# Expert-weight loading regrouped into two DMAs with a reordered turn, retimed pipeline hooks on the scalar engine, and a lighter end to the expert block

A Trainium2 kernel in raw Bass, reviewed for correctness before it was run.

## The reference

~~~python
import numpy as np
import jax
import jax.numpy as jnp
def _softmax(x, axis=-1):
    return jax.nn.softmax(x, axis=axis)
def _gelu(x):
    return jax.nn.gelu(x, approximate=True)
def _silu(x):
    return jax.nn.silu(x)
def _sigmoid(x):
    return jax.nn.sigmoid(x)
def _layernorm(x, axis=-1, eps=1e-05):
    m = jnp.mean(x, axis=axis, keepdims=True)
    v = jnp.var(x, axis=axis, keepdims=True)
    return (x - m) / jnp.sqrt(v + eps)
def _scatter_add(tgt, idx, src, axis=0):
    return tgt.at[idx].add(src)
def _segment_sum(src, seg, n):
    return jax.ops.segment_sum(src, seg, n)
kernel_name = 'mk_adaln_d1_jaxref_r8_8ff9f5'
def setup_inputs(seed: int=0):
    np.random.seed(seed)
    _w = jnp.asarray
    def _L0_attn_setup():
        import jax, jax.numpy as jnp
        import numpy as np
        EPS_RMS = 1e-06
        EPS_GN = 1e-05
        def rms_norm(x, w, eps=EPS_RMS):
            var = jnp.mean(x * x, axis=-1, keepdims=True)
            return w * (x * jax.lax.rsqrt(var + eps))
        key = jax.random.key(seed)
        B, T, D, H, LORA, F = (4, 256, 128, 16, 64, 512)
        dk = D // H
        ks = jax.random.split(key, 20)
        s = 0.02
        def n(k, shape, scale=s):
            return jax.random.normal(k, shape, dtype=jnp.float32) * scale
        return {'x': n(ks[0], (B, T, D), 1.0), 'ln1_w': jnp.ones((D,), jnp.float32), 'mu_r': jax.random.uniform(ks[1], (D,), jnp.float32), 'mu_k': jax.random.uniform(ks[2], (D,), jnp.float32), 'mu_v': jax.random.uniform(ks[3], (D,), jnp.float32), 'mu_w': jax.random.uniform(ks[4], (D,), jnp.float32), 'mu_g': jax.random.uniform(ks[5], (D,), jnp.float32), 'Wr': n(ks[6], (D, D)), 'Wk': n(ks[7], (D, D)), 'Wv': n(ks[8], (D, D)), 'Wg': n(ks[9], (D, D)), 'Wo': n(ks[10], (D, D)), 'w0': n(ks[11], (D,), 0.5), 'wA': n(ks[12], (D, LORA)), 'wB': n(ks[13], (LORA, D)), 'u': n(ks[14], (H, dk), 0.5), 'gn_w': jnp.ones((H, dk), jnp.float32), 'gn_b': jnp.zeros((H, dk), jnp.float32), 'ln2_w': jnp.ones((D,), jnp.float32), 'ffn_w1': n(ks[15], (D, F)), 'ffn_w2': n(ks[16], (F, D))}
    _L0_attn_in = _L0_attn_setup()
    def _L0_ffn_setup():
        import jax, jax.numpy as jnp
        import numpy as np
        TOP_K = 2
        EPS = 1e-09
        key = jax.random.key(seed)
        ks = jax.random.split(key, 6)
        B, T, D, H, E = (4, 256, 128, 256, 8)
        x = jax.random.normal(ks[0], (B, T, D), dtype=jnp.float32)
        Wg = jax.random.normal(ks[1], (E, D), dtype=jnp.float32) * 0.02
        W1 = jax.random.normal(ks[2], (E, 2 * H, D), dtype=jnp.float32) * 0.02
        b1 = jax.random.normal(ks[3], (E, 2 * H), dtype=jnp.float32) * 0.02
        Wo = jax.random.normal(ks[4], (D, H), dtype=jnp.float32) * 0.02
        bo = jax.random.normal(ks[5], (D,), dtype=jnp.float32) * 0.02
        return {'x': x, 'Wg': Wg, 'W1': W1, 'b1': b1, 'Wo': Wo, 'bo': bo}
    _L0_ffn_in = _L0_ffn_setup()
    _L0_c = _w((lambda *s: np.random.randn(*s).astype(np.float32) * 0.05)(8, 128))
    _L0_wmod = _w((lambda *s: np.random.randn(*s).astype(np.float32) * 0.05)(128, 6 * 128) * 128 ** (-0.5))
    _d = {'L0_attn_x': _L0_attn_in['x'], 'L0_attn_ln1_w': _L0_attn_in['ln1_w'], 'L0_attn_mu_r': _L0_attn_in['mu_r'], 'L0_attn_mu_k': _L0_attn_in['mu_k'], 'L0_attn_mu_v': _L0_attn_in['mu_v'], 'L0_attn_mu_w': _L0_attn_in['mu_w'], 'L0_attn_mu_g': _L0_attn_in['mu_g'], 'L0_attn_Wr': _L0_attn_in['Wr'], 'L0_attn_Wk': _L0_attn_in['Wk'], 'L0_attn_Wv': _L0_attn_in['Wv'], 'L0_attn_Wg': _L0_attn_in['Wg'], 'L0_attn_Wo': _L0_attn_in['Wo'], 'L0_attn_w0': _L0_attn_in['w0'], 'L0_attn_wA': _L0_attn_in['wA'], 'L0_attn_wB': _L0_attn_in['wB'], 'L0_attn_u': _L0_attn_in['u'], 'L0_attn_gn_w': _L0_attn_in['gn_w'], 'L0_attn_gn_b': _L0_attn_in['gn_b'], 'L0_attn_ln2_w': _L0_attn_in['ln2_w'], 'L0_attn_ffn_w1': _L0_attn_in['ffn_w1'], 'L0_attn_ffn_w2': _L0_attn_in['ffn_w2'], 'L0_ffn_Wg': _L0_ffn_in['Wg'], 'L0_ffn_W1': _L0_ffn_in['W1'], 'L0_ffn_b1': _L0_ffn_in['b1'], 'L0_ffn_Wo': _L0_ffn_in['Wo'], 'L0_ffn_bo': _L0_ffn_in['bo'], 'L0_c': _L0_c, 'L0_wmod': _L0_wmod}
    _x0 = _d['L0_attn_x']
    _d['L0_attn_x'] = jax.random.normal(jax.random.fold_in(jax.random.key(seed), 1), (8, 1024, 128), dtype=_x0.dtype)
    del _x0
    return _d
def reference(L0_attn_x, L0_attn_ln1_w, L0_attn_mu_r, L0_attn_mu_k, L0_attn_mu_v, L0_attn_mu_w, L0_attn_mu_g, L0_attn_Wr, L0_attn_Wk, L0_attn_Wv, L0_attn_Wg, L0_attn_Wo, L0_attn_w0, L0_attn_wA, L0_attn_wB, L0_attn_u, L0_attn_gn_w, L0_attn_gn_b, L0_attn_ln2_w, L0_attn_ffn_w1, L0_attn_ffn_w2, L0_ffn_Wg, L0_ffn_W1, L0_ffn_b1, L0_ffn_Wo, L0_ffn_bo, L0_c, L0_wmod):
    def _L0_attn_ref(x, ln1_w, mu_r, mu_k, mu_v, mu_w, mu_g, Wr, Wk, Wv, Wg, Wo, w0, wA, wB, u, gn_w, gn_b, ln2_w, ffn_w1, ffn_w2):
        import jax, jax.numpy as jnp
        import numpy as np
        EPS_RMS = 1e-06
        EPS_GN = 1e-05
        def rms_norm(x, w, eps=EPS_RMS):
            var = jnp.mean(x * x, axis=-1, keepdims=True)
            return w * (x * jax.lax.rsqrt(var + eps))
        B, T, D = x.shape
        H, dk = u.shape
        h = rms_norm(x, ln1_w)
        xx = jnp.pad(h[:, :-1], ((0, 0), (1, 0), (0, 0))) - h
        xr = h + xx * mu_r
        xk = h + xx * mu_k
        xv = h + xx * mu_v
        xw = h + xx * mu_w
        xg = h + xx * mu_g
        r = (xr @ Wr).reshape(B, T, H, dk)
        k = (xk @ Wk).reshape(B, T, H, dk)
        v = (xv @ Wv).reshape(B, T, H, dk)
        g = jax.nn.silu(xg @ Wg)
        w = w0 + jnp.tanh(xw @ wA) @ wB
        decay = jnp.exp(-jnp.exp(w)).reshape(B, T, H, dk)
        rT = jnp.moveaxis(r, 1, 0)
        kT = jnp.moveaxis(k, 1, 0)
        vT = jnp.moveaxis(v, 1, 0)
        dT = jnp.moveaxis(decay, 1, 0)
        def step(S, inps):
            rt, kt, vt, dt = inps
            kv = kt[..., :, None] * vt[..., None, :]
            o = jnp.einsum('bhk,bhkv->bhv', rt, S + u[None, :, :, None] * kv)
            S = dt[..., None] * S + kv
            return (S, o)
        S0 = jnp.zeros((B, H, dk, dk), x.dtype)
        _, oT = jax.lax.scan(step, S0, (rT, kT, vT, dT))
        o = jnp.moveaxis(oT, 0, 1)
        mean = jnp.mean(o, axis=-1, keepdims=True)
        var = jnp.var(o, axis=-1, keepdims=True)
        o = (o - mean) * jax.lax.rsqrt(var + EPS_GN) * gn_w + gn_b
        o = (o * g.reshape(B, T, H, dk)).reshape(B, T, D)
        x = x + o @ Wo
        h2 = rms_norm(x, ln2_w)
        x = x + jax.nn.gelu(h2 @ ffn_w1, approximate=False) @ ffn_w2
        return x
    def _L0_ffn_ref(x, Wg, W1, b1, Wo, bo):
        import jax, jax.numpy as jnp
        import numpy as np
        TOP_K = 2
        EPS = 1e-09
        E = Wg.shape[0]
        gate_logits = jnp.einsum('btd,ed->bte', x, Wg)
        gate_scores = jax.nn.softmax(gate_logits, axis=-1)
        topk_val, topk_idx = jax.lax.top_k(gate_scores, TOP_K)
        topk_val = topk_val / (topk_val.sum(axis=-1, keepdims=True) + EPS)
        comb = (jax.nn.one_hot(topk_idx, E, dtype=x.dtype) * topk_val[..., None]).sum(axis=-2)
        out = jnp.zeros_like(x)
        for e in range(E):
            h = jnp.einsum('btd,hd->bth', x, W1[e]) + b1[e]
            a, b = jnp.split(h, 2, axis=-1)
            g = a * jax.nn.sigmoid(b)
            eo = jnp.einsum('bth,dh->btd', g, Wo) + bo
            out = out + eo * comb[..., e:e + 1]
        return out
    x = L0_attn_x
    mod = (_silu(L0_c) @ L0_wmod).reshape(L0_c.shape[0], 6, 1, -1)
    sa, ca, ga, sb, cb, gb = (mod[:, 0], mod[:, 1], mod[:, 2], mod[:, 3], mod[:, 4], mod[:, 5])
    ga = (2 * (ga >= 0) - 1) * jnp.maximum(jnp.abs(ga), 0.25)
    gb = (2 * (gb >= 0) - 1) * jnp.maximum(jnp.abs(gb), 0.25)
    h = _layernorm(x, axis=-1) * (1 + ca) + sa
    x = x + ga * _L0_attn_ref(h, L0_attn_ln1_w, L0_attn_mu_r, L0_attn_mu_k, L0_attn_mu_v, L0_attn_mu_w, L0_attn_mu_g, L0_attn_Wr, L0_attn_Wk, L0_attn_Wv, L0_attn_Wg, L0_attn_Wo, L0_attn_w0, L0_attn_wA, L0_attn_wB, L0_attn_u, L0_attn_gn_w, L0_attn_gn_b, L0_attn_ln2_w, L0_attn_ffn_w1, L0_attn_ffn_w2)
    h = _layernorm(x, axis=-1) * (1 + cb) + sb
    x = x + gb * _L0_ffn_ref(h, L0_ffn_Wg, L0_ffn_W1, L0_ffn_b1, L0_ffn_Wo, L0_ffn_bo)
    return x
_drawn_inputs = setup_inputs
def setup_inputs(seed=0):
    import zlib
    import numpy as np
    out = dict(_drawn_inputs(seed))
    spreads = {'L0_attn_ln1_w': (1.0, 0.6),
     'L0_attn_gn_w': (1.0, 0.6),
     'L0_attn_gn_b': (0.0, 0.8),
     'L0_attn_ln2_w': (1.0, 0.6)}
    factors = {'L0_attn_mu_r': 8.0,
     'L0_attn_mu_k': 8.0,
     'L0_attn_mu_v': 8.0,
     'L0_attn_mu_w': 8.0,
     'L0_attn_mu_g': 8.0,
     'L0_attn_Wr': 8.0,
     'L0_attn_Wk': 8.0,
     'L0_attn_Wv': 8.0,
     'L0_attn_Wg': 8.0,
     'L0_attn_Wo': 8.0,
     'L0_attn_w0': 8.0,
     'L0_attn_wA': 8.0,
     'L0_attn_wB': 8.0,
     'L0_attn_u': 8.0,
     'L0_attn_ffn_w1': 4.154,
     'L0_attn_ffn_w2': 4.09,
     'L0_ffn_Wg': 8.0,
     'L0_ffn_W1': 8.0,
     'L0_ffn_b1': 64.0,
     'L0_ffn_Wo': 8.0,
     'L0_ffn_bo': 64.0}
    for name, (base, spread) in spreads.items():
        noise = np.random.default_rng([zlib.crc32(name.encode()), seed]).standard_normal(out[name].shape)
        drawn = base * np.exp(spread * noise) if base else spread * noise
        out[name] = jnp.asarray(drawn.astype(out[name].dtype))
    for name, factor in factors.items():
        out[name] = (out[name] * factor).astype(out[name].dtype)
    return out
~~~

## The kernel before

This version passed the check below.

Parts that the change does not touch are left out, as marked.

~~~python
from contextlib import ExitStack
import numpy as np
import concourse.bass as bass
from concourse import mybir
F32 = mybir.dt.float32
F32R = mybir.dt.float32r
I32 = mybir.dt.int32
ALU = mybir.AluOpType
ACT = mybir.ActivationFunctionType
AX_X = mybir.AxisListType.X
P = 128
EPS_LN = 1e-5
EPS_RMS = 1e-6
EPS_GN = 1e-5
EPS_TOPK = 1e-9
GATE_MIN = 0.25
SKEW = 1
ID, LOW, HIGH, BOTH, TAG = range(5)
GATE, TAGS, ROW = P, 2 * P, 2 * P + TAG
PACK = 1 << 12
WHOLE = float(3 << 22)
class Signals:
    def __init__(self, nc, block, names, lists):
        self.by_name = {n: nc.alloc_semaphore(f"{block}_{n}") for n in names}
        for n, k in lists.items():
            self.by_name[n] = [nc.alloc_semaphore(f"{block}_{n}{i}") for i in range(k)]
# ... lines 27 to 32 left out
class Router:
    PEAK, FIRST, SECOND, DEN, GAIN, NEXT, TOP, CODE, FLAG, GAP = range(10)
    TWO_FOUND, CHOSEN, TAGGED, PLACED, STEPS = 7, 14, 25, 27, 30
# ... lines 36 to 116 left out
class Table:
    SIZES, ENDS, DONE, NEXT_DONE, GAPS, BEFORE, STEPPED, FULL = range(8)
    EARLY_STEPS, LATE_STEPS = 14, 20
# ... lines 120 to 175 left out
    def step_back(self):
        self.did(self.chained().scalar_tensor_tensor(out=self.at[:, 2:3], in0=self.at[:, 2:3], scalar=-float(P), in1=self.at[:, 0:1], op0=ALU.add, op1=ALU.min))
        self.did(self.chained().tensor_tensor(self.at[:, 3:4], self.at[:, 0:1], self.at[:, 2:3], ALU.subtract))
def after(eng, sem, tile, step=1, k=1):
    value = tile * step + k
    if isinstance(value, int) and value <= 0:
        return
    eng.wait_ge(sem, value)
def build(nc, ins, out):
    x_in = ins["L0_attn_x"]
    B, T, D = x_in.shape
    H, DK = ins["L0_attn_u"].shape
    LORA = ins["L0_attn_wA"].shape[1]
    FF = ins["L0_attn_ffn_w1"].shape[1]
    E, H2, _ = ins["L0_ffn_W1"].shape
    HE = H2 // 2
    NT = 512
    NQ = NT // P
    TPB = T // NT
    TILES = B * TPB
    RG = 4 * NQ
    CLASSES, STRIDE = E * (E - 1) // 2, TILES * NT + P
    NF = FF // P
# ... lines 199 to 201 left out
    mods_dram = nc.dram_tensor("mods_scratch", (B, 6, D), F32, kind="Internal").ap()
    b1_dram = nc.dram_tensor("b1_scratch", (2, E * H2), F32, kind="Internal").ap()
    EARLY = TILES - 4
    pay_dram = nc.dram_tensor("tokens_scratch", (EARLY * NT, D), F32, kind="Internal").ap()
    sorted_dram = nc.dram_tensor("sorted_scratch", (CLASSES * STRIDE, ROW), F32, kind="Internal").ap()
# ... lines 207 to 210 left out
    with ExitStack() as keep:
        ident = keep.enter_context(nc.sbuf_tensor("ident", [P, P], F32))
        with nc.sbuf_tensor("h_all", [P, TILES, NQ, P], F32) as h_all:
            pass
        w_hi, w_lo = (keep.enter_context(nc.sbuf_tensor(n, [P, E, H2], F32R)) for n in ("w_hi", "w_lo"))
        assert 2 * E * H2 <= TILES * NT and H2 == NT
        logits = keep.enter_context(nc.sbuf_tensor("logits", [P, TILES * NQ, E], F32))
        expert_rank = keep.enter_context(nc.sbuf_tensor("expert_rank", [P, E], F32))
        out_w = keep.enter_context(nc.sbuf_tensor("out_w", [P, NH2, P], F32))
        tags = keep.enter_context(nc.sbuf_tensor("tags", [P, EARLY * NQ - RG, TAG], F32))
        state_rows = keep.enter_context(nc.sbuf_tensor("state_rows", [P, max(DK * (1 + T), 2 * RG * ROW)], F32))
        last_rows = state_rows[:, 0:2 * RG * ROW].rearrange("p (g c) -> p g c", c=ROW)
        dest = keep.enter_context(nc.sbuf_tensor("dest", [P, TILES * NQ], I32))
        below, ones = (keep.enter_context(nc.sbuf_tensor(n, [P, P], F32)) for n in ("below", "ones"))
        starts, codes, pair_steps = (keep.enter_context(nc.sbuf_tensor(n, [P, CLASSES], F32)) for n in ("starts", "codes", "pair_steps"))
        column = keep.enter_context(nc.sbuf_tensor("column", [P, 2], F32))
        row_table, pair_table = (keep.enter_context(nc.sbuf_tensor(n, [1, early_groups + late_groups], I32)) for n in ("row_table", "pair_table"))
        work, done = keep.enter_context(nc.sbuf_tensor("work", [P, 8, CLASSES], F32)), keep.enter_context(nc.sbuf_tensor("done", [P, 1 + CLASSES], F32))
        at = keep.enter_context(nc.sbuf_tensor("at", [P, 6], F32))
        hits, mask = (keep.enter_context(nc.sbuf_tensor(n, [P, RG, E], F32)) for n in ("hits", "mask"))
        sel, pos = (keep.enter_context(nc.sbuf_tensor(n, [P, RG, CLASSES], F32)) for n in ("sel", "pos"))
        tot, off, carry_on = (keep.enter_context(nc.sbuf_tensor(n, [P, CLASSES, 1 + RG], F32)) for n in ("tot", "off", "carry_on"))
        small, share = keep.enter_context(nc.sbuf_tensor("small", [P, 10, RG], F32)), keep.enter_context(nc.sbuf_tensor("share", [P, 2, RG], F32))
        with nc.sbuf_tensor("rs_prod", [P, 2, 4, NT], F32) as rs_prod:
            pass
        bias_all = keep.enter_context(nc.sbuf_tensor("bias_all", [P, E * H2], F32R))
# ... lines 237 to 244 left out
def attention_block(nc, ins, x_rows, mods_dram, pay_dram, sorted_dram, out_rows, b1_dram, ident, h_all, kept,
                    B, D, H, DK, LORA, NF, E, NT, NQ, TPB, TILES):
    LAST = TILES - 1
    ORDER = [0, 2, 4, 6, 1, 3, 5, 7]
    (ROW_LN1, ROW_MUR, ROW_MUK, ROW_MUV, ROW_MUW, ROW_MUG, ROW_W0, ROW_U, ROW_LN2, ROW_GNW, ROW_GNB) = range(11)
    NROWS = 11
    NMIX = ROW_MUG - ROW_MUR + 1
# ... lines 252 to 255 left out
    RG = hits.shape[1]
    CLASSES, STRIDE = sel.shape[2], TILES * NT + P
    H2 = w_hi.shape[2]
    BATCH = RG // NQ
    BATCHES, LISTED = TILES // BATCH, early // BATCH
# ... lines 261 to 263 left out
    ROUTE_LAG = BATCH + 7
    MIX_R, MIX_K, MIX_V, MIX_W, MIX_G = (row - ROW_MUR for row in (ROW_MUR, ROW_MUK, ROW_MUV, ROW_MUW, ROW_MUG))
    NOW, BEFORE = range(2)
    SPREADS, GATES = 4, 3
    B1_TILE = TILES - 10
    SA, A1, GA, SB, A2, GB = range(6)
    PITCH = state_rows.shape[1] // DK // 4 * 4
    assert PITCH >= SKEW + 1 + TPB * NT
    with ExitStack() as ctx:
        def sb(name, shape, dt=F32):
            return ctx.enter_context(nc.sbuf_tensor(name, shape, dt))
        def bank(name):
            return ctx.enter_context(nc.psum_tensor(name, [P, 512], F32))
# ... lines 277 to 336 left out
        key, decay = bank("key"), bank("decay")
        split_banks = ps_f + [ps_o, key, decay, ps_k2]
        SPLIT_BANKS = len(split_banks)
        w_full = gel + v_spread
        assert E <= len(w_full)
        s = Signals(nc, "attention", (
            "vectors_in weights_in more_in cond_in ident_zero ident_ready wpad_zero consts_ready route_consts "
            "cols_ps cols_ready selectors_part gate_ps gate_ready silu_ready cT_ps cT_ready "
            "mod_ps mod_copied mod_step mod_ready mod_stored first_mods_ps first_mods_ready setup_step weights_step mix_ready "
            "ln1_stats ln1_mv ln1_ve ln1_rstd xn1_ready h_scaled h_ready ssq1_ready rms1_ve rms1_rstd hn_ready "
            "hnT_ps hnT_ready hnlo_ready k_ps v_ps vT_ready "
            "lora_ps lora_ready w_ps expw_ready d_ready r_ps r_ready "
            "g_ps silu_set ruk_ready bonus_ps bonus_ready red_even red_odd "
            "o_ready cen_ps osq_ready var_ready sd_ready rsg_ready onorm_ready onT_ps wo_ready ogated_ready wo_ps x1_ready "
            "ssq3_ready rms2_ve rms2_rstd h2_ready h2T_ps h2T_ready h2lo_ready ffn2_ps y_ready y_gated x2_ready "
            "shift1_ready shift2_ready scan_ready rs_ready kv_ready ln2_stats ln2_mv ln2_ve ln2_rstd xn4_ready h3_scaled h3_ready h3T_ps h3T_ready logits_ps logits_ready "
            "small_ps small_ready expert_in expert_ps expert_hi expert_lo b1_ready b1_stored bias_in route_step exps_ready ranks_ps totals_ps totals_ready unlisted_ready blank_stored last_staged gates_in gates_spread last_listed tags_set out_w_in listed table_step table_ps").split(),
            {"early_in": 2, "late_in": 2, "x_loaded": 2, "xre_loaded": 2, "x2_stored": 2, "h3_stored": 2, "staged": 2, "listed": 2, "v_spread": SPREADS,
             "ffn1_ps": NF, "gelu_ready": NF})
        MAX_LAG = 11
        CONSTS, ROUTE_CONSTS = 6 + DK, 36
        BIAS_AT, CLEAR_AT = 5, 1
        TABLE_AT = early + ROUTE_LAG
        WEIGHTS_AT, FIRST_PRODUCT_AT, GATE_AT, FIRST_KEY_AT = 2, 1, 5, 1
        ROWS_AT, EXPERTS_AT = TILES + 5, TILES + 4
        GATES_AT = ROWS_AT + 1
        CH = NT // P
        VECTOR_EXPERTS = E
        def beside(t, tile, work, *args):
            if isinstance(t, int) and t == tile:
                work(*args)
        def run_pipeline(step, before):
            for it in range(TILES + MAX_LAG):
                if it in before:
                    before[it]()
                step(lambda lag: [(it - lag, (it - lag) % 2, (it - lag) // TPB)] if 0 <= it - lag <= LAST else [],
                     lambda lag: [((it - ROUTE_LAG - lag) // BATCH) for _ in range(1)
                                  if (it - ROUTE_LAG - lag) % BATCH == 0 and 0 <= (it - ROUTE_LAG - lag) // BATCH < BATCHES])
        def quarters(ap):
            return ap.rearrange("p (q d) -> p q d", q=NQ)
        def mod_row(which, batch):
            row = mods_early[:, batch % 2, which, :] if which < GA else mods_late[:, batch % 2, which - GA, :]
            return row.unsqueeze(1).broadcast_to([P, NQ, P])
        def await_row(eng, loaded, batch):
            if batch > 0:
                eng.wait_ge(loaded[batch % 2], 16 * ((batch + 1) // 2))
        block = ctx.enter_context(nc.Block(no_gpsimd_drain=True))
        @block.sync
        def _(sp):
            def load_tokens(t, p):
# ... lines 387 to 389 left out
            def load_late(b):
                sp.dma_start(mods_late[:, b % 2], mods_dram[b, GA:GB, :].unsqueeze(0).broadcast_to([P, 3, P])).then_inc(s["late_in"][b % 2], 16)
            sp.dma_start(c_rows, ins["L0_c"]).then_inc(s["cond_in"], 16)
            sp.dma_start(staged[:, 0:6, :].rearrange("p a d -> p (a d)"), ins["L0_wmod"]).then_inc(s["cond_in"], 16)
            for row, name in ((ROW_LN1, "ln1_w"), (ROW_MUR, "mu_r"), (ROW_MUK, "mu_k"), (ROW_MUV, "mu_v"),
                              (ROW_MUW, "mu_w"), (ROW_MUG, "mu_g"), (ROW_W0, "w0"), (ROW_LN2, "ln2_w")):
                sp.dma_start(rows[row:row + 1, :], ins["L0_attn_" + name].rearrange("(a d) -> a d", a=1)) \
                    .then_inc(s["vectors_in"], 16)
            sp.dma_start(rows[ROW_U:ROW_U + 1, :].rearrange("a (h k) -> a h k", h=H),
                         ins["L0_attn_u"].rearrange("(a h) k -> a h k", a=1)).then_inc(s["vectors_in"], 16)
            for i, name in enumerate(("gn_w", "gn_b")):
                sp.dma_start(gn_rows[i:i + 1, :].rearrange("a (h j) -> a h j", h=H),
                             ins["L0_attn_" + name].rearrange("(a h) j -> a h j", a=1)).then_inc(s["vectors_in"], 16)
            for tile in range(2):
                load_tokens(tile, tile)
            sp.wait_ge(s["wpad_zero"], 2)
            sp.dma_start(wa[:, 0:LORA], ins["L0_attn_wA"]).then_inc(s["weights_in"], 16)
            sp.wait_ge(s["mod_ps"], 2)
            for i, name in enumerate(("Wk", "Wv", "Wr", "Wg")):
                sp.dma_start(staged[:, i, :], ins["L0_attn_" + name]).then_inc(s["weights_in"], 16)
            sp.wait_ge(s["mod_ready"], 1)
            sp.dma_start(mods_dram, mod_rows).then_inc(s["mod_stored"], 16)
            sp.dma_start(w1_full, ins["L0_attn_ffn_w1"]).then_inc(s["weights_in"], 16)
            sp.dma_start(wb[0:LORA, :], ins["L0_attn_wB"]).then_inc(s["weights_in"], 16)
            sp.wait_ge(s["mod_stored"], 16)
            load_early(1)
            load_late(1)
            for j in range(DK):
                sp.dma_start(wo[j * H:(j + 1) * H, :],
                             ins["L0_attn_Wo"].rearrange("(h j) d -> j h d", j=DK)[j]).then_inc(s["more_in"], 16)
            sp.dma_start(w2[:], ins["L0_attn_ffn_w2"].rearrange("(c p) d -> p c d", p=P)).then_inc(s["more_in"], 16)
            sp.dma_start(gate_rows[:], ins["L0_ffn_Wg"]).then_inc(s["more_in"], 16)
            sp.dma_start(b1_raw, ins["L0_ffn_b1"]).then_inc(s["more_in"], 16)
            def store_blank():
                sp.wait_ge(s["unlisted_ready"], 2)
# ... lines 425 to 437 left out
            def spread_value(idx, t, p):
# ... lines 439 to 444 left out
                sp.dma_start(v_spread[idx % SPREADS][:], vT[p][j * H:(j + 1) * H, :].unsqueeze(1).broadcast_to([H, DK, NT])) \
                    .then_inc(s["v_spread"][idx % SPREADS], 16)
            def step(tile, batch):
                for t, p, b in tile(0):
                    if t >= 2:
# ... lines 450 to 532 left out
        def _(pool):
# ... lines 534 to 563 left out
            pool.memset(carry_on[:, :, 0:1], 0.0).then_inc(s["route_consts"], 1)
            pool.iota(tags[:, :, ID:ID + 1], [[P, early * NQ - RG]], base=0, channel_multiplier=1, allow_small_or_imprecise_dtypes=True).then_inc(s["route_consts"], 1)
            pool.iota(starts[:], [[STRIDE, CLASSES]], base=P, channel_multiplier=0, allow_small_or_imprecise_dtypes=True).then_inc(s["route_consts"], 1)
            pool.iota(column[:], [[1, 2]], base=0, channel_multiplier=1, allow_small_or_imprecise_dtypes=True).then_inc(s["route_consts"], 1)
            pool.memset(unlisted[:], 0.0).then_inc(s["unlisted_ready"], 1)
            pool.wait_ge(s["unlisted_ready"], 1)
# ... lines 570 to 593 left out
            def products(idx, p):
                pool.tensor_tensor(rs_prod[:, p, idx % 4], rT[p][:], state[idx][:, p * NT:(p + 1) * NT], ALU.mult).then_inc(s["rs_ready"], 1)
            def step(tile, batch):
                for t, p, b in tile(8):
                    after(pool, s["xn4_ready"], t)
# ... lines 599 to 714 left out
            def number_last():
                pool.wait_ge(s["rs_ready"], TILES * DK)
                pool.iota(last_rows[:, :, TAGS + ID:TAGS + ID + 1], [[P, 2 * RG]], base=(early * NQ - RG) * P, channel_multiplier=1, allow_small_or_imprecise_dtypes=True).then_inc(s["tags_set"], 1)
            run_pipeline(step, {})
            for k in range(2):
# ... lines 720 to 722 left out
        def _(act):
            act.wait_ge(s["cond_in"], 32)
            act.activation(c_act, c_rows, ACT.Silu).then_inc(s["silu_ready"], 1)
            act.wait_ge(s["cT_ps"], 1)
            act.activation(c_cols[:], ps_k1[:, 0:B], ACT.Copy).then_inc(s["cT_ready"], 1)
            for i in range(2):
                act.wait_ge(s["mod_ps"], i + 1)
                act.activation(mod_rows[:, 3 * i:3 * i + 3, :].rearrange("b a d -> b (a d)"), ps_f[i][0:B, 0:3 * P],
                               ACT.Copy).then_inc(s["mod_copied"], 1)
            act.wait_ge(s["cols_ps"], 1)
            act.activation(cols[:], ps_k2[:, 0:NROWS], ACT.Copy).then_inc(s["cols_ready"], 1)
            act.wait_ge(s["consts_ready"], CONSTS)
            act.wait_ge(s["first_mods_ps"], 1)
            act.activation(mods_early[:, 0], quarters(decay[:])[:, 0:2], ACT.Copy).then_inc(s["first_mods_ready"], 1)
            act.activation(mods_late[:, 0, 0:2], quarters(decay[:])[:, 2:4], ACT.Copy).then_inc(s["first_mods_ready"], 1)
            act.activation(mods_late[:, 0, 2], ps_m[:, 0:P], ACT.Copy).then_inc(s["first_mods_ready"], 1)
            def keep_gate():
                act.wait_ge(s["gate_ps"], 1)
                act.activation(gate_w[:], ps_m[:, 0:E], ACT.Copy).then_inc(s["gate_ready"], 1)
            def sum_squares(src, room, dst, done):
                for q in range(NQ):
# ... lines 744 to 749 left out
            def scale_rows(dst, src, scale, done):
                for q in range(NQ):
                    ins_ = act.activation(dst[:, q, :], src[:, q, :], ACT.Copy, scale=scale[:, q:q + 1])
                ins_.then_inc(done, 1)
            def step(tile, batch):
                for t, p, b in tile(2):
                    after(act, s["expw_ready"], t)
# ... lines 757 to 765 left out
                for t, p, b in tile(1):
                    after(act, s["hnT_ps"], t)
                    if p == 1:
                        act.activation(hnT_hi[1][:, 0:1], hnT_hi[0][:, NT:NT + 1], ACT.Copy)
                    act.activation(hnT_hi[p][:, 1:NT + 1], ps_f[0][:], ACT.Copy).then_inc(s["hnT_ready"], 1)
                for r in batch(1):
                    act.wait_ge(s["totals_ps"], r + 1)
# ... lines 773 to 791 left out
                for t, p, b in tile(1):
                    after(act, s["r_ps"], t)
                    act.activation(rT[p][:], ps_f[1][:], ACT.Copy).then_inc(s["r_ready"], 1)
                for t, p, b in tile(4):
                    after(act, s["x1_ready"], t)
                    sum_squares(h_all[:, t], h2, ssq3, s["ssq3_ready"])
                for t, p, b in tile(1):
                    after(act, s["v_ps"], t)
                    after(act, s["kv_ready"], t - 2, DK, DK)
                    act.activation(vT[p][:], ps_f[0][:], ACT.Copy).then_inc(s["vT_ready"], 1)
                for t, p, b in tile(5):
                    after(act, s["ffn1_ps"][3], t)
# ... lines 804 to 834 left out
                    act.activation(exp_w[:], ps_f[0][:], ACT.Exp, bias=cols[:, ROW_W0:ROW_W0 + 1]).then_inc(s["expw_ready"], 1)
                for r in batch(0):
                    act.wait_ge(s["route_step"], r * Router.STEPS + Router.TWO_FOUND)
                    lg = logits[:, r * RG:(r + 1) * RG, :].rearrange("p g e -> p (g e)")
                    act.activation(lg, lg, ACT.Exp)
                    act.activation(small[:, Router.GAIN, :], small[:, Router.SECOND, :], ACT.Exp).then_inc(s["exps_ready"], 1)
                for t, p, b in tile(7):
                    after(act, s["h3T_ps"], t)
                    act.activation(h3T[:], ps_m[:], ACT.Copy).then_inc(s["h3T_ready"], 1)
                    beside(t, LAST - 1, round_experts, 2, 6)
                    beside(t, LAST, round_experts, 7, E)
                for t, p, b in tile(4):
                    after(act, s["h2T_ps"], t)
                    act.activation(h2T_hi[:], ps_k2[:], ACT.Copy).then_inc(s["h2T_ready"], 1)
            def keep_small():
                act.wait_ge(s["small_ps"], 1)
                act.activation(out_w[:], ps_k1[:, 0:NH2 * P].rearrange("p (h d) -> p h d", h=NH2), ACT.Copy).then_inc(s["small_ready"], 1)
            def load_experts():
                w_dram = ins["L0_ffn_W1"].rearrange("e (c p) d -> e p c d", p=P)
                act.wait_ge(s["red_odd"], TILES)
                act.wait_ge(s["d_ready"], TILES)
                act.dma_start(out_w_rows, ins["L0_ffn_Wo"]).then_inc(s["out_w_in"], 16)
                for e in range(E):
                    act.dma_start(rs_prod[:, e // 4, e % 4].rearrange("p (c d) -> p c d", d=P), w_dram[e]).then_inc(s["expert_in"], 16)
            def spread_gates():
                act.wait_ge(s["gates_in"], 16 * 2 * BATCH // TPB)
                for i in range(2 * BATCH // TPB):
                    first = i * TPB * NQ
                    ins_ = act.activation(last_rows[:, first + 1:first + TPB * NQ, GATE:TAGS],
                                          last_rows[:, first:first + 1, GATE:TAGS].broadcast_to([P, TPB * NQ - 1, P]), ACT.Copy)
                ins_.then_inc(s["gates_spread"], 1)
            def round_experts(first, end):
                act.wait_ge(s["y_ready"], TILES)
                for e in range(first, end):
                    act.wait_ge(s["expert_ps"], e + 1)
                    act.activation(w_full[e][:], split_banks[e % SPLIT_BANKS][:], ACT.Copy)
                    act.activation(w_hi[:, e], split_banks[e % SPLIT_BANKS][:], ACT.Copy).then_inc(s["expert_hi"], 1)
            def split_bias():
                act.wait_ge(s["more_in"], 16 * (DK + 3))
                act.activation(b1_hi, b1_raw, ACT.Copy).then_inc(s["b1_ready"], 1)
                act.wait_ge(s["cols_ready"], 1)
                act.activation(wo_shift[:], wo[:], ACT.Copy, scale=cols[:, ROW_GNB:ROW_GNB + 1]).then_inc(s["wo_ready"], 1)
                act.wait_ge(s["wo_ready"], 1)
                act.activation(wo[:], wo[:], ACT.Copy, scale=cols[:, ROW_GNW:ROW_GNW + 1]).then_inc(s["wo_ready"], 1)
            run_pipeline(step, {FIRST_KEY_AT + 1: keep_gate, BIAS_AT - 2: split_bias, EXPERTS_AT: load_experts, GATES_AT: spread_gates})
            act.wait_ge(s["small_ready"], 1)
        @block.tensor
        def _(pe):
            pe.wait_ge(s["ident_ready"], 1)
            pe.wait_ge(s["silu_ready"], 1)
            pe.transpose(ps_k1[:, 0:B], c_act, ident[0:B, 0:B]).then_inc(s["cT_ps"], 1)
            pe.wait_ge(s["cT_ready"], 1)
            for i in range(2):
                pe.matmul(ps_f[i][0:B, 0:3 * P], c_cols[:], staged[:, 3 * i:3 * i + 3, :].rearrange("p a d -> p (a d)"),
                          start=True, stop=True).then_inc(s["mod_ps"], 1)
            pe.wait_ge(s["vectors_in"], 16 * NROWS)
            pe.transpose(ps_k2[:, 0:ROW_GNW], rows, ident[0:ROW_GNW, 0:ROW_GNW])
            pe.wait_ge(s["setup_step"], 2)
            pe.transpose(ps_k2[:, ROW_GNW:NROWS], gn_turned, ident[0:2, 0:2]).then_inc(s["cols_ps"], 1)
            pe.wait_ge(s["mod_ready"], 1)
            pe.wait_ge(s["consts_ready"], CONSTS)
            pe.matmul(decay[:], first_row, mod_rows[:, 0:4, :].rearrange("b a d -> b (a d)"), start=True, stop=True)
            pe.matmul(ps_m[:, 0:P], first_row, mod_rows[:, 4, :], start=True, stop=True).then_inc(s["first_mods_ps"], 1)
            pe.wait_ge(s["first_mods_ready"], 3)
            pe.wait_ge(s["mod_copied"], 2)
# ... lines 900 to 913 left out
            def reduce_heads(p, half, done):
                for quad in range(4):
                    mm = pe.matmul(ps_o[32 * quad:32 * quad + 32, :], reduce_w[:, half, :], rs_prod[:, p, quad],
                                   start=(half == 0), stop=(half == 1))
                mm.then_inc(done, 1)
            def ffn1(c):
                dst = ps_k2 if c % 2 == 0 else ps_m
                cs = slice(c * P, (c + 1) * P)
                pe.matmul(dst[:], w1_hi[:, cs], h2T_hi[:], start=True, stop=False)
                pe.matmul(dst[:], w1_hi[:, cs], h2T_lo[:], start=False, stop=False)
                pe.matmul(dst[:], w1_lo[:, cs], h2T_hi[:], start=False, stop=True).then_inc(s["ffn1_ps"][c], 1)
            def mixed(dst, m, p, done):
                for a, cols_of in ((NOW, slice(1, NT + 1)), (BEFORE, slice(0, NT))):
# ... lines 927 to 930 left out
            def project(dst, w, src, done):
                pe.matmul(dst[:], w[:], src[:], start=True, stop=True).then_inc(done, 1)
            def step(tile, batch):
                for t, p, b in tile(3):
                    after(pe, s["rs_ready"], t, DK, 4)
# ... lines 936 to 988 left out
                for r in batch(1):
                    pe.wait_ge(s["logits_ready"], min((r + 1) * BATCH + 1, TILES))
                    pe.wait_ge(s["route_step"], r * Router.STEPS + Router.CHOSEN)
                    pe.matmul(ps_m[:, 0:RG * CLASSES], ones[:], sel[:].rearrange("p g e -> p (g e)"), start=True, stop=True).then_inc(s["totals_ps"], 1)
                for t, p, b in tile(5):
                    after(pe, s["h2T_ready"], t)
# ... lines 995 to 999 left out
                for t, p, b in tile(4):
# ... lines 1001 to 1003 left out
                    for q in range(NQ):
                        pe.matmul(ps_k1[:, q * P:(q + 1) * P], gate[t % GATES][:, q * P:(q + 1) * P], wo_shift[:], start=True, stop=False)
                        mm = pe.matmul(ps_k1[:, q * P:(q + 1) * P], o_gated[:, q * P:(q + 1) * P], wo[:], start=False, stop=True)
                    mm.then_inc(s["wo_ps"], 1)
                for t, p, b in tile(5):
# ... lines 1009 to 1027 left out
                for t, p, b in tile(3):
                    after(pe, s["o_ready"], t)
                    for q in range(NQ):
                        mm = pe.matmul(ps_k1[:, q * P:(q + 1) * P], o_sum[:, q * P:(q + 1) * P], center_w[:], start=True, stop=True)
                    mm.then_inc(s["cen_ps"], 1)
                for t, p, b in tile(1):
                    after(pe, s["hnT_ready"], t)
                    after(pe, s["hnlo_ready"], t)
                    after(pe, s["r_ready"], t)
                    mixed(ps_f[1], MIX_W, p, s["lora_ps"])
                for r in batch(1):
                    pe.wait_ge(s["totals_ready"], r + 1)
                    after(pe, s["gelu_ready"][3], min(r * BATCH + ROUTE_LAG - 4, LAST))
                    pe.matmul(ps_m[:, 0:RG * CLASSES], below[:], sel[:].rearrange("p g e -> p (g e)"), start=True, stop=True).then_inc(s["ranks_ps"], 1)
            def turn_small():
                pe.wait_ge(s["x1_ready"], TILES)
                pe.wait_ge(s["out_w_in"], 16)
                for h in range(NH2):
                    mm = pe.transpose(ps_k1[:, h * P:(h + 1) * P], out_w_rows[:, h * P:(h + 1) * P], ident[:])
                mm.then_inc(s["small_ps"], 1)
            def turn_experts(first, end):
                pe.wait_ge(s["expert_in"], 16 * E)
                for e in range(first, end):
                    if split_banks[e % SPLIT_BANKS] is ps_k2:
                        pe.wait_ge(s["y_ready"], TILES)
                    if e >= SPLIT_BANKS:
                        pe.wait_ge(s["expert_hi"], e - SPLIT_BANKS + 1)
                    for c in range(CH):
                        mm = pe.transpose(split_banks[e % SPLIT_BANKS][:, c * P:(c + 1) * P], rs_prod[:, e // 4, e % 4, c * P:(c + 1) * P], ident[:])
                    mm.then_inc(s["expert_ps"], 1)
            run_pipeline(step, {FIRST_PRODUCT_AT: await_weights, GATE_AT: await_gate})
            pe.wait_ge(s["logits_ready"], TILES)
            pe.wait_ge(s["table_step"], Table.EARLY_STEPS + Table.LATE_STEPS)
            for i, c in enumerate((0, 1, 4, 3)):
                pe.transpose(ps_m[0:1, i * P:(i + 1) * P], at[:, c:c + 1], ident[:])
            pe.matmul(ps_k1[:, 0:P], at[:, 5:6].broadcast_to([P, P]), ident[:], start=True, stop=True).then_inc(s["table_ps"], 1)
        @block.vector
        def _(dve):
            dve.wait_ge(s["ident_ready"], 1)
            dve.wait_ge(s["consts_ready"], CONSTS)
# ... lines 1068 to 1094 left out
            def prepare_weights():
# ... lines 1096 to 1116 left out
                dve.tensor_tensor(w1_lo[:], w1_full, w1_hi[:].bitcast(F32), ALU.subtract).then_inc(s["setup_step"], 1)
            def split_bias():
                dve.wait_ge(s["b1_ready"], 1)
                dve.tensor_tensor(b1_lo, b1_raw, b1_hi.bitcast(F32), ALU.subtract).then_inc(s["b1_ready"], 1)
# ... lines 1121 to 1130 left out
            def scan(idx, p):
                first = 0.0 if p == 0 else state[idx][:, NT:NT + 1]
                dve.tensor_tensor_scan(state[idx][:, 1 + p * NT:1 + (p + 1) * NT], decay[:], kv[idx % 2][:], first, ALU.mult, ALU.add) \
                    .then_inc(s["scan_ready"], 1)
            def step(tile, batch):
                for t, p, b in tile(1):
                    after(dve, s["ln1_stats"], t)
# ... lines 1138 to 1374 left out
            def experts_rest():
                for e in range(VECTOR_EXPERTS):
                    dve.wait_ge(s["expert_hi"], e + 1)
                    dve.wait_ge(s["x2_ready"], E + e + 1)
                    dve.tensor_tensor(w_lo[:, e], w_full[e][:], w_hi[:, e].bitcast(F32), ALU.subtract).then_inc(s["expert_lo"], 1)
            run_pipeline(step, {WEIGHTS_AT: prepare_weights, BIAS_AT: split_bias, TABLE_AT: early_table})
            late_table()
# ... lines 1382 to 1388 left out
def expert_block(nc, ins, out_rows, sorted_dram, ident, kept,
                 B, D, E, HE, NH2, NT, NQ, TPB, TILES):
    (w_hi, w_lo, out_w, logits, expert_rank, tags, state_rows, last_rows, dest, below, ones, starts, codes, pair_steps, column, row_table, pair_table,
     work, done, at, hits, mask, sel, pos, tot, off, carry_on, small, share, rs_prod, bias_all, early_groups, late_groups, early) = kept
    left_out = work[:].rearrange("p a e -> p (a e)")[:, 0:late_groups]
    H2 = 2 * HE
    RG = hits.shape[1]
    CLASSES, STRIDE = sel.shape[2], TILES * NT + P
    GROUPS = early_groups + late_groups
    PAIRS, EARLY_PAIRS = (GROUPS + 1) // 2, early_groups // 2
    LOADS, RESULTS = 6, 4
    LATE_BATCH = early * NQ
    with ExitStack() as ctx:
        def sb(name, shape, dt=F32):
            return ctx.enter_context(nc.sbuf_tensor(name, shape, dt))
        def bank(name):
            return ctx.enter_context(nc.psum_tensor(name, [P, 512], F32))
# ... lines 1406 to 1412 left out
        gT = [sb(f"gT{i}", [P, NH2, 2 * P]) for i in range(2)]
        index = [sb(f"index{i}", [P, 2], I32) for i in range(RESULTS)]
        res = [sb(f"res{i}", [P, 2, P]) for i in range(RESULTS)]
        ps_t = [bank(f"ps_t{i}") for i in range(2)]
        ps_a, ps_b = ([bank(f"ps_{n}{i}") for i in range(2)] for n in ("a", "b"))
        ps_n, ps_y = bank("ps_n"), bank("ps_y")
        s = Signals(nc, "experts", (
            "small_in parts_set xT_ps xT_hi_ready xT_lo_ready a_ps b_ps sig_a_ready sig_b_ready half_ready glu_a glu_b glu_ready "
            "gT_ps gT_ready y_ps biased res_ready listed").split(),
            {"x_in": LOADS, "stored": RESULTS})
        def members(k):
            return min(2, GROUPS - 2 * k)
        def count_to(k, ring):
            return sum(members(j) for j in range(k % ring, k + 1, ring))
        def slot(j):
            return 2 * (j // 2 % LOADS) + j % 2
        def share_of(j, which):
            return xg[:, slot(j), TAGS + which:TAGS + which + 1]
        block = ctx.enter_context(nc.Block())
        @block.sync
        def _(sp):
            def load_group(j):
                k = j // 2
                if k >= LOADS and j % 2 == 0:
                    sp.wait_ge(s["stored"][(k - LOADS) % RESULTS], 16 * count_to(k - LOADS, RESULTS))
                row = sp.value_load(row_table[0:1, j:j + 1], min_val=0, max_val=CLASSES * STRIDE - P)
                sp.dma_start(xg[:, slot(j), :], sorted_dram[bass.ds(row, P), :]).then_inc(s["x_in"][k % LOADS], 16)
            for j in range(2 * LOADS):
                load_group(j)
                if j == 1:
                    sp.dma_start(out_b[:], ins["L0_ffn_bo"].unsqueeze(0).broadcast_to([P, P])).then_inc(s["small_in"], 16)
            for j in range(2 * LOADS, GROUPS):
                if j == early_groups:
                    sp.wait_ge(s["listed"], 16 * RG)
                load_group(j)
        @block.tensor
        def _(pe):
            def turn(k):
# ... lines 1451 to 1457 left out
            def expert(dst, first, k, i, done_):
                cols_of = slice(i * P, (i + 1) * P)
                w_first, w_rest, bias = (w[:, bass.ds(first, H2)] for w in (w_hi[:].rearrange("p e h -> p (e h)"), w_lo[:].rearrange("p e h -> p (e h)"), bias_all))
                pe.matmul(dst[:], parts[:], bias, start=True, stop=False)
                pe.matmul(dst[:], xT_hi[k % 2][:, cols_of], w_first, start=False, stop=False)
                pe.matmul(dst[:], xT_hi[k % 2][:, cols_of], w_rest, start=False, stop=False)
                pe.matmul(dst[:], xT_lo[k % 2][:, cols_of], w_first, start=False, stop=True).then_inc(done_, 1)
            def group(k, i):
                j = 2 * k + i
# ... lines 1467 to 1506 left out
        def _(act):
            def round_pair(k):
                n = members(k)
                act.wait_ge(s["xT_ps"], k + 1)
                if k >= 2:
                    act.wait_ge(s["b_ps"], 2 * (k - 1))
                act.activation(xT_hi[k % 2][:, 0:n * P], ps_t[k % 2][:, 0:n * P], ACT.Copy).then_inc(s["xT_hi_ready"], 1)
            def gates(j):
                act.wait_ge(s["a_ps"], j + 1)
# ... lines 1516 to 1520 left out
            def keep_glu(k):
                n = members(k)
                act.wait_ge(s["gT_ps"], k + 1)
                if k >= 2:
                    act.wait_ge(s["y_ps"], k - 1)
                act.activation(gT[k % 2][:, :, 0:n * P], ps_n[:].rearrange("p (h c) -> p h c", h=NH2)[:, :, 0:n * P], ACT.Copy).then_inc(s["gT_ready"], 1)
            round_pair(0)
            for k in range(PAIRS):
# ... lines 1529 to 1624 left out
_INS = ["L0_attn_x", "L0_attn_ln1_w", "L0_attn_mu_r", "L0_attn_mu_k", "L0_attn_mu_v", "L0_attn_mu_w", "L0_attn_mu_g",
# ... lines 1626 to 1628 left out
def kernel(**inputs):
# ... lines 1630 to 1633 left out
    for name in _INS:
        a = np.ascontiguousarray(inputs[name])
        arrays[f"in_{name}"] = a
        args[name] = nc.dram_tensor(f"in_{name}", a.shape, mybir.dt.from_np(a.dtype), kind="ExternalInput").ap()
    shape = inputs["L0_attn_x"].shape
    out = nc.dram_tensor("out_0", shape, F32, kind="ExternalOutput").ap()
# ... lines 1640 to 1643 left out
~~~

## The change

The change cuts work at the end of the attention pipeline. The eight per-expert loads of `L0_ffn_W1` become two DMAs with long contiguous runs: each partition takes four adjacent rows of every expert. The resulting row order is undone when the scalar engine copies the transposed blocks out of PSUM. The loads start one iteration earlier, the scalar engine's list of hooks becomes shorter, and the expert block ends without the GpSimd drain.

~~~diff
--- before.py
+++ after.py
@@ -357,10 +357,9 @@
         CONSTS, ROUTE_CONSTS = 6 + DK, 36
         BIAS_AT, CLEAR_AT = 5, 1
         TABLE_AT = early + ROUTE_LAG
         WEIGHTS_AT, FIRST_PRODUCT_AT, GATE_AT, FIRST_KEY_AT = 2, 1, 5, 1
-        ROWS_AT, EXPERTS_AT = TILES + 5, TILES + 4
-        GATES_AT = ROWS_AT + 1
+        ROWS_AT, EXPERTS_AT = TILES + 5, TILES + 3
         CH = NT // P
         VECTOR_EXPERTS = E
         def beside(t, tile, work, *args):
             if isinstance(t, int) and t == tile:
@@ -849,14 +848,14 @@
             def keep_small():
                 act.wait_ge(s["small_ps"], 1)
                 act.activation(out_w[:], ps_k1[:, 0:NH2 * P].rearrange("p (h d) -> p h d", h=NH2), ACT.Copy).then_inc(s["small_ready"], 1)
             def load_experts():
-                w_dram = ins["L0_ffn_W1"].rearrange("e (c p) d -> e p c d", p=P)
+                w_dram = ins["L0_ffn_W1"].rearrange("e (p c) d -> p e (c d)", c=CH)
                 act.wait_ge(s["red_odd"], TILES)
                 act.wait_ge(s["d_ready"], TILES)
                 act.dma_start(out_w_rows, ins["L0_ffn_Wo"]).then_inc(s["out_w_in"], 16)
-                for e in range(E):
-                    act.dma_start(rs_prod[:, e // 4, e % 4].rearrange("p (c d) -> p c d", d=P), w_dram[e]).then_inc(s["expert_in"], 16)
+                for i in range(2):
+                    act.dma_start(rs_prod[:, i], w_dram[:, i * E // 2:(i + 1) * E // 2]).then_inc(s["expert_in"], 16)
             def spread_gates():
                 act.wait_ge(s["gates_in"], 16 * 2 * BATCH // TPB)
                 for i in range(2 * BATCH // TPB):
                     first = i * TPB * NQ
@@ -866,18 +865,19 @@
             def round_experts(first, end):
                 act.wait_ge(s["y_ready"], TILES)
                 for e in range(first, end):
                     act.wait_ge(s["expert_ps"], e + 1)
-                    act.activation(w_full[e][:], split_banks[e % SPLIT_BANKS][:], ACT.Copy)
-                    act.activation(w_hi[:, e], split_banks[e % SPLIT_BANKS][:], ACT.Copy).then_inc(s["expert_hi"], 1)
+                    turned = split_banks[e % SPLIT_BANKS][:].rearrange("q (c p) -> q p c", c=CH)
+                    act.activation(w_full[e][:].rearrange("q (p c) -> q p c", c=CH), turned, ACT.Copy)
+                    act.activation(w_hi[:, e].rearrange("q (p c) -> q p c", c=CH), turned, ACT.Copy).then_inc(s["expert_hi"], 1)
             def split_bias():
                 act.wait_ge(s["more_in"], 16 * (DK + 3))
                 act.activation(b1_hi, b1_raw, ACT.Copy).then_inc(s["b1_ready"], 1)
                 act.wait_ge(s["cols_ready"], 1)
                 act.activation(wo_shift[:], wo[:], ACT.Copy, scale=cols[:, ROW_GNB:ROW_GNB + 1]).then_inc(s["wo_ready"], 1)
                 act.wait_ge(s["wo_ready"], 1)
                 act.activation(wo[:], wo[:], ACT.Copy, scale=cols[:, ROW_GNW:ROW_GNW + 1]).then_inc(s["wo_ready"], 1)
-            run_pipeline(step, {FIRST_KEY_AT + 1: keep_gate, BIAS_AT - 2: split_bias, EXPERTS_AT: load_experts, GATES_AT: spread_gates})
+            run_pipeline(step, {FIRST_KEY_AT + 1: keep_gate, BIAS_AT - 2: split_bias, EXPERTS_AT: load_experts})
             act.wait_ge(s["small_ready"], 1)
         @block.tensor
         def _(pe):
             pe.wait_ge(s["ident_ready"], 1)
@@ -1045,9 +1045,9 @@
                 for h in range(NH2):
                     mm = pe.transpose(ps_k1[:, h * P:(h + 1) * P], out_w_rows[:, h * P:(h + 1) * P], ident[:])
                 mm.then_inc(s["small_ps"], 1)
             def turn_experts(first, end):
-                pe.wait_ge(s["expert_in"], 16 * E)
+                pe.wait_ge(s["expert_in"], 16 * 2)
                 for e in range(first, end):
                     if split_banks[e % SPLIT_BANKS] is ps_k2:
                         pe.wait_ge(s["y_ready"], TILES)
                     if e >= SPLIT_BANKS:
@@ -1427,9 +1427,9 @@
         def slot(j):
             return 2 * (j // 2 % LOADS) + j % 2
         def share_of(j, which):
             return xg[:, slot(j), TAGS + which:TAGS + which + 1]
-        block = ctx.enter_context(nc.Block())
+        block = ctx.enter_context(nc.Block(no_gpsimd_drain=True))
         @block.sync
         def _(sp):
             def load_group(j):
                 k = j // 2
~~~

## The check

The check is the build for the chip, then a run in the instruction-level simulator with its race detector on. The run must end, and the outputs must be finite and agree with the reference within bounds. The ways it can end:

A. it passes
B. a data race: two accesses to the same memory (SBUF, PSUM or DRAM) that nothing orders, a PSUM bank conflict among them
C. a semaphore race: a wait that different increments can meet, or an increment or clear that is not ordered with a wait and can change what the wait sees
D. deadlock or hang: instructions wait on each other for ever, whether the build finds the cycle, the simulator stops, or the run times out
E. NaN or inf turns up in an output or on the way
F. wrong values: finite, but they differ from the reference by more than the check allows
G. a read of memory that was never written or still holds another tile's data, or an access out of bounds
H. the build refuses the kernel: no space, an operand or instruction that the hardware rules do not allow, or a check of the builder such as low-precision accumulation
I. the chip stops the program with an error

## The review, before the run

Sizes: TILES = 16, NT = 512, NQ = 4, RG = 16, BATCH = 4, TPB = 2, E = 8, CH = 4, LAST = 15. `run_pipeline` runs 27 iterations (0 to 26).

**Expert load, layout.** `rearrange("e (p c) d -> p e (c d)", c=CH)` puts row 4p+c of expert e at partition p, columns c·128+d. The slices are `0:4` and `4:8`, each [128, 4, 512], which matches `rs_prod[:, i]`. `turn_experts` still reads `rs_prod[:, e // 4, e % 4, c*P:(c+1)*P]`, so PSUM column c·128+p holds row 4p+c. `turned` views that as (p, c), and the destination view `"q (p c) -> q p c"` writes column 4p+c. The hidden-unit order is therefore natural again in both `w_full` and `w_hi`. Safe. The strided PSUM read costs only time.

**`expert_in`.** Two DMAs of 16 make 32, and the visible wait is `16 * 2`. The Trainium skill's page "DMA: Bandwidth & Descriptors" says only the full count means that all data has landed, and this wait asks for the full count of both. Safe.

**`EXPERTS_AT` = 19 instead of 20.** `load_experts` still waits for `red_odd` and `d_ready` at TILES. The lag-3 reductions of tile 15 belong to PE iteration 18, so the scalar engine can block at the start of iteration 19 without a cycle. Those reductions also order the loads after the readers of `rs_prod`. `out_w_rows` has a hidden allocation. Its guard is unchanged, but the scalar engine's iteration-19 waits no longer precede the DMA, which leaves a small race risk.

**`no_gpsimd_drain=True` in the expert block.** The attention block already uses it. The `stored` semaphores account for the output writes, although the final waits are hidden. Small risk.

**Spreading the gates, the place that deserves the least trust.** The old scalar hook list ended in `GATES_AT: spread_gates`, with `GATES_AT` = 22, well inside the 27 iterations. The new list is `{FIRST_KEY_AT + 1: keep_gate, BIAS_AT - 2: split_bias, EXPERTS_AT: load_experts}`. The function is still defined, but the diff adds no call to it anywhere. The hunk line offsets balance, so nothing else was inserted or removed.

`spread_gates` is the visible producer of `gates_spread`: `ins_.then_inc(s["gates_spread"], 1)`. After the change that count stays at 0.

The work was not optional. The function waits for 16·2·4/2 = 64 on `gates_in`, which is four DMAs, one per batch index. It then copies the gate from row `first` to rows `first+1 .. first+7` of `last_rows`, for `first` = 0, 8, 16, 24. That makes 28 of the 32 rows. `last_rows` covers routing batches 2 and 3: `number_last` numbers it from `(early * NQ - RG) * P`.

Routing of batch 2 begins at iteration 11+8 = 19, and its rows must reach `sorted_dram` before the expert block reads the early groups. The scatter of complete rows must therefore follow the spread. The old version passed with the race detector on, and `gates_spread` is the semaphore named for that edge. Its consumer lies in omitted lines that the diff does not alter. Such a wait for at least 1 can never be met, so that engine stops, the scatter does not happen and the block cannot end.

If no engine waited on it, 28 gate slices would hold leftover scan state from the shared `state_rows`, or its never-written gaps. At PITCH 1040 each state holds at most about 1026 columns. The result would then be wrong values or an unwritten read. Only a second, hidden call of `spread_gates` would save this version, and the old hook makes that implausible.

**Other checks.** The visible code uses `GATES_AT` only in the removed lines. A hidden use would be a NameError at build. The numerics of the hi/lo split are unchanged.

Chances: A 5%, B 3%, C 1%, D 80%, E 1%, F 4%, G 3%, H 2%, I 1%.

Forecast: D.

## The result

The version deadlocked.

~~~text
DeadlockException: Deadlock detected!
simulate(): machine quiescent with 5 timeline(s) still parked — deadlock:
  core 0 I-1942: parked on SemWait { wait: SyncWait { sync_type: semaphore, id: 215, ant_name: Some("attention_gates_spread"), wait_mode: sem_ge_imm, wait_value: Some(1), wait_reg: None }, receive_overhead_ns: 8 }
  core 0 I-7414: parked on SemWait { wait: SyncWait { sync_type: semaphore, id: 97, ant_name: Some("barrier_Pool_Activation_PE_DVE_SP_release"), wait_mode: sem_ge_imm, wait_value: Some(1), wait_reg: None }, receive_overhead_ns: 4 }
  core 0 I-7416: parked on SemWait { wait: SyncWait { sync_type: semaphore, id: 97, ant_name: Some("barrier_Pool_Activation_PE_DVE_SP_release"), wait_mode: sem_ge_imm, wait_value: Some(1), wait_reg: None }, receive_overhead_ns: 12 }
  core 0 I-7418: parked on SemWait { wait: SyncWait { sync_type: semaphore, id: 97, ant_name: Some("barrier_Pool_Activation_PE_DVE_SP_release"), wait_mode: sem_ge_imm, wait_value: Some(1), wait_reg: None }, receive_overhead_ns: 11 }
  core 0 I-7420: parked on SemWait { wait: SyncWait { sync_type: semaphore, id: 97, ant_name: Some("barrier_Pool_Activation_PE_DVE_SP_release"), wait_mode: sem_ge_imm, wait_value: Some(1), wait_reg: None }, receive_overhead_ns: 0 }
  Core 0: PL is stuck at I-1942 (EventSemaphore, just before kernel.py:580): attention_gates_spread (Sem215) is 0 and must be >= 1. Nothing found on this core adds to it.
  Core 0: DVE is stuck at I-7418 (EventSemaphore): barrier_Pool_Activation_PE_DVE_SP_release (Sem97) is 0 and must be >= 1. PL I-7422 (EventSemaphore, just before kernel.py:31) would add 4, but comes 36 instructions after I-1942, where PL is stuck; 2 more instructions would add to it.
  Core 0: ACT is stuck at I-7414 (EventSemaphore): barrier_Pool_Activation_PE_DVE_SP_release (Sem97) is 0 and must be >= 1. PL I-7422 (EventSemaphore, just before kernel.py:31) would add 4, but comes 36 instructions after I-1942, where PL is stuck; 2 more instructions would add to it.
  Core 0: PE is stuck at I-7416 (EventSemaphore): barrier_Pool_Activation_PE_DVE_SP_release (Sem97) is 0 and must be >= 1. PL I-7422 (EventSemaphore, just before kernel.py:31) would add 4, but comes 36 instructions after I-1942, where PL is stuck; 2 more instructions would add to it.
  Core 0: SP is stuck at I-7420 (EventSemaphore): barrier_Pool_Activation_PE_DVE_SP_release (Sem97) is 0 and must be >= 1. PL I-7422 (EventSemaphore, just before kernel.py:31) would add 4, but comes 36 instructions after I-1942, where PL is stuck; 2 more instructions would add to it.
~~~

## The repair

A later version passed the same check. Against the failing version:

~~~diff
--- before.py
+++ after.py
@@ -353,18 +353,19 @@
             "small_ps small_ready expert_in expert_ps expert_hi expert_lo b1_ready b1_stored bias_in route_step exps_ready ranks_ps totals_ps totals_ready unlisted_ready blank_stored last_staged gates_in gates_spread last_listed tags_set out_w_in listed table_step table_ps").split(),
             {"early_in": 2, "late_in": 2, "x_loaded": 2, "xre_loaded": 2, "x2_stored": 2, "h3_stored": 2, "staged": 2, "listed": 2, "v_spread": SPREADS,
              "ffn1_ps": NF, "gelu_ready": NF})
         MAX_LAG = 11
         CONSTS, ROUTE_CONSTS = 6 + DK, 36
         BIAS_AT, CLEAR_AT = 5, 1
         TABLE_AT = early + ROUTE_LAG
         WEIGHTS_AT, FIRST_PRODUCT_AT, GATE_AT, FIRST_KEY_AT = 2, 1, 5, 1
         ROWS_AT, EXPERTS_AT = TILES + 5, TILES + 3
+        GATES_AT = ROWS_AT + 1
         CH = NT // P
         VECTOR_EXPERTS = E
         def beside(t, tile, work, *args):
             if isinstance(t, int) and t == tile:
                 work(*args)
         def run_pipeline(step, before):
             for it in range(TILES + MAX_LAG):
                 if it in before:
                     before[it]()
@@ -870,19 +871,19 @@
                     act.activation(w_full[e][:].rearrange("q (p c) -> q p c", c=CH), turned, ACT.Copy)
                     act.activation(w_hi[:, e].rearrange("q (p c) -> q p c", c=CH), turned, ACT.Copy).then_inc(s["expert_hi"], 1)
             def split_bias():
                 act.wait_ge(s["more_in"], 16 * (DK + 3))
                 act.activation(b1_hi, b1_raw, ACT.Copy).then_inc(s["b1_ready"], 1)
                 act.wait_ge(s["cols_ready"], 1)
                 act.activation(wo_shift[:], wo[:], ACT.Copy, scale=cols[:, ROW_GNB:ROW_GNB + 1]).then_inc(s["wo_ready"], 1)
                 act.wait_ge(s["wo_ready"], 1)
                 act.activation(wo[:], wo[:], ACT.Copy, scale=cols[:, ROW_GNW:ROW_GNW + 1]).then_inc(s["wo_ready"], 1)
-            run_pipeline(step, {FIRST_KEY_AT + 1: keep_gate, BIAS_AT - 2: split_bias, EXPERTS_AT: load_experts})
+            run_pipeline(step, {FIRST_KEY_AT + 1: keep_gate, BIAS_AT - 2: split_bias, EXPERTS_AT: load_experts, GATES_AT: spread_gates})
             act.wait_ge(s["small_ready"], 1)
         @block.tensor
         def _(pe):
             pe.wait_ge(s["ident_ready"], 1)
             pe.wait_ge(s["silu_ready"], 1)
             pe.transpose(ps_k1[:, 0:B], c_act, ident[0:B, 0:B]).then_inc(s["cT_ps"], 1)
             pe.wait_ge(s["cT_ready"], 1)
             for i in range(2):
                 pe.matmul(ps_f[i][0:B, 0:3 * P], c_cols[:], staged[:, 3 * i:3 * i + 3, :].rearrange("p a d -> p (a d)"),
~~~

## Which parts matter

Each of these was run through the same check:

- only the part of the repair at lines 362 to 362 (from `CH = NT // P`) of the failing version: deadlocked, as before

## Why

**The fault.** The change takes one entry out of the scalar engine's hook list. The old call was `run_pipeline(step, {FIRST_KEY_AT + 1: keep_gate, BIAS_AT - 2: split_bias, EXPERTS_AT: load_experts, GATES_AT: spread_gates})`. The new call ends at `EXPERTS_AT: load_experts`. The constant `GATES_AT = ROWS_AT + 1` goes as well. The function `spread_gates` is still defined, but the changed code has no call of it.

**What is lost.** With TILES = 16, `ROWS_AT` is 21 and `GATES_AT` was 22. `run_pipeline` counts `it` from 0 to 26, so the hook used to run once, at the start of iteration 22. It waited for `16 * 2 * BATCH // TPB` = 64 on `gates_in`. It then copied the gates of four batch rows into 28 row groups of `last_rows`, and ended with `ins_.then_inc(s["gates_spread"], 1)`. Without the call, neither the copies nor the increment are emitted.

**How the message comes about.** The waiter is on the Pool engine: I-1942 needs `attention_gates_spread` to be at least 1. The simulator reports that it is 0 and adds "Nothing found on this core adds to it." The missing increment belonged in ACT's stream, ahead of ACT's final `act.wait_ge(s["small_ready"], 1)` and so ahead of the barrier at which ACT is parked.

The other four engines are not a second fault. ACT, PE, DVE and SP are each at the release wait of one barrier. Pool's I-7422 would add 4 to that semaphore, but it stands 36 instructions after I-1942 in Pool's own stream. The four wait for Pool, and Pool waits for an instruction that is in no stream. This is a missing signal, not a cycle.

**The repair.** Two lines return. The hook entry `GATES_AT: spread_gates` is the one that cures: it puts back the wait on `gates_in`, the four copies into 28 row groups and the increment that Pool needs. It does not merely silence the wait, because the copies that the semaphore announces come back with it. The line `GATES_AT = ROWS_AT + 1` only gives the hook its iteration. Run alone, that line deadlocked as before. The hook line alone was not run; by the code it would name an undefined `GATES_AT`.

**What has nothing to do with it.** The repair leaves the following in place, and the later version passed:
- the two-DMA load of `L0_ffn_W1` and the wait `16 * 2`;
- the `turned` views;
- `EXPERTS_AT = TILES + 3`;
- `no_gpsimd_drain=True` in the expert block.

**What the evidence leaves open.** Pool's wait and the code that uses the spread gates lie in left-out lines. The log does not say which block's barrier the four engines reached; the end of the attention block fits, but no printed line proves it. What would follow if Pool's wait were also removed was not run.

## On a chip

A chip would hang as well: the code that is left holds a Pool wait on a semaphore that no instruction increments, and the other engines wait behind Pool at a barrier. The Trainium skill's page "Debugging Trainium Hangs" names an unsatisfiable set of semaphore waits as a cause of kernel hangs. This rests on that page and the simulator's report; no run on a chip is shown.

## The review in hindsight

The review was right in letter and in cause. The deciding step was to compare the old hook list with the new one and to follow the dropped function to its signal: "`spread_gates` is the visible producer of `gates_spread`: `ins_.then_inc(s["gates_spread"], 1)`. After the change that count stays at 0."

It could not see the consumer, since Pool's wait is in left-out lines. It inferred one from the semaphore's name and from the need to scatter complete rows, and it said so. The simulator confirmed this: Pool is parked on a wait for that semaphore to reach 1, and the other four engines stand behind it at a barrier.

The places it closed or left as small risks also held, as far as the check shows. The repaired version keeps the new load layout, the earlier `EXPERTS_AT` and `no_gpsimd_drain=True`, and it passed. No real flaw shows in the argument.

## What to carry to other kernels

When a change drops an entry from a table of hooks or callbacks, list every semaphore that the dropped function increments and look for another producer of each. A function that is still defined but no longer called emits no instructions, so a wait left on another engine cannot be met if nothing else increments its semaphore. When several engines are parked at one barrier, look first for the engine that has not reached its own increment of that barrier; here the four barrier waits all stood behind one missing increment.
